# A change to a kernel

A Trainium2 kernel in Tile for eight cores. Each change is traced through the code before it is run; then its result is given, and at the end why.

## The inputs

From the reference program:

~~~python
kernel_name = 'mk_macaron_d2_jaxref_r8_098385'
~~~

The reference program's inputs, by name, type and shape, before any split over the cores:

~~~text
L0_attn_Z_in: bfloat16 [4, 256, 256]
L0_attn_A_l: bfloat16 [32, 32]
L0_attn_r_l: bfloat16 [1]
L0_attn_B_l: bfloat16 [32, 32]
L0_attn_C_l: bfloat16 [32, 32]
L0_ffn_rn_pre1: bfloat16 [256]
L0_ffn_rn_pre2: bfloat16 [256]
L0_ffn_rn_post1: bfloat16 [256]
L0_ffn_rn_post2: bfloat16 [256]
L0_ffn_rn_post: bfloat16 [256]
L0_ffn_w_gate: bfloat16 [256, 1024]
L0_ffn_w_up: bfloat16 [256, 1024]
L0_ffn_w_down: bfloat16 [1024, 256]
L0_ffn_router_w: bfloat16 [256, 8]
L0_ffn_router_scale: bfloat16 [256]
L0_ffn_per_expert_scale: bfloat16 [8]
L0_ffn_we_gate: bfloat16 [8, 256, 128]
L0_ffn_we_up: bfloat16 [8, 256, 128]
L0_ffn_we_down: bfloat16 [8, 128, 256]
L1_attn_w_dkv: bfloat16 [128, 256]
L1_attn_w_q: bfloat16 [256, 256]
L1_attn_w_uk: bfloat16 [256, 128]
L1_attn_w_uv: bfloat16 [256, 128]
L1_attn_w_o: bfloat16 [256, 256]
L1_ffn_wg: bfloat16 [256, 8]
L1_ffn_w1: bfloat16 [8, 128, 256]
L1_ffn_w2: bfloat16 [8, 256, 128]
~~~

## The kernel

This version passes the check below.

~~~python
import numpy as np
from concourse import mybir
import concourse.bass as bass
from concourse.libnrt import (
    PhysicalAddress,
    get_dma_mask_from_physical,
    logical_to_physical_core_id,
)
BF = mybir.dt.bfloat16
FH = mybir.dt.float16
F32 = mybir.dt.float32
ALU = mybir.AluOpType
ACT = mybir.ActivationFunctionType
AX = mybir.AxisListType
POOL = mybir.EngineType.Pool
ENG = {mybir.EngineType.PE, mybir.EngineType.Activation, mybir.EngineType.DVE, mybir.EngineType.Pool}
NEG = -30000.0
RT = (1.0 + 1e-6) ** -0.5
def input_shard_spec():
    return {"L0_attn_Z_in": (("core_a", "core_b"), "hbm", None)}
def _route(arm, target):
    phys = logical_to_physical_core_id(target, arm.node_id_4)
    pa = PhysicalAddress.from_phys(phys, node_id=arm.node_id_4)
    mask = get_dma_mask_from_physical(arm.pa.phys, pa.phys)
    return dict(pid=pa.pnc, routing_id=pa.rid, dma_engine_mask=mask), bin(mask).count("1")
def _count(arm, source, target):
    a, b = (logical_to_physical_core_id(k, arm.node_id_4) for k in (source, target))
    return bin(get_dma_mask_from_physical(a, b)).count("1")
def kernel(tc, ins, outs):
    nc = tc.nc
    V, S, G, PE = nc.vector, nc.scalar, nc.gpsimd, nc.tensor
    out = outs[0]
    groups = [list(range(8))]
    pcol = np.zeros((8, 128, 4), np.float32)
    for k in range(8):
        half = k % 2
        pcol[k, :, 0] = 1.0
        if half == 0:
            pcol[k, :32, 0] = 0.0
        pcol[k, :, 1] = 1.0 - half
        pcol[k, :, 2] = half
    pcol_d = nc.inline_tensor(pcol, name="pcol_d")
    eps_row = np.zeros((2, 385), np.float16)
    eps_row[:, 0:128] = 1.0
    eps_row[0, 384] = 0.016
    eps_row[1, 384] = 0.016 - np.float64(eps_row[0, 384])
    eps_d = nc.inline_tensor(eps_row, name="eps_d")
    ident_d = nc.inline_tensor(np.eye(128, dtype=np.float16), name="ident_d")
    qi, ki = np.meshgrid(np.arange(128), np.arange(128), indexing="ij")
    own = np.where(ki <= qi, (ki - qi) / 16.0, NEG)
    own_d = nc.inline_tensor(np.stack([own, own.T], 1).astype(np.float16), name="own_d")
    rem = [np.full((128, 128), NEG), (ki - qi - 128) / 16.0]
    rem_d = nc.inline_tensor(np.stack([np.stack([rem[k % 2], rem[k % 2].T], 1) for k in range(8)]).astype(np.float16),
                             name="rem_d")
    with (
        tc.sbuf_pool(name="w", bufs=1) as W,
        tc.sbuf_pool(name="a", bufs=2) as A,
        tc.sbuf_pool(name="st", bufs=2) as ST,
        tc.psum_pool(name="ps", bufs=8) as PS,
        tc.manual_schedule(engines=ENG),
    ):
        def ps(shape, dtype=F32):
            return PS.tile(shape, dtype, tag="ps", name="ps")
        xb = W.tile([128, 256], BF, name="xb")
        wg = W.tile([128, 2, 1024], BF, name="wg")
        wu = W.tile([128, 2, 1024], BF, name="wu")
        eg = W.tile([128, 8, 2, 128], BF, name="eg")
        eu = W.tile([128, 8, 2, 128], BF, name="eu")
        wd = W.tile([128, 8, 256], BF, name="wd")
        ed = W.tile([128, 8, 256], BF, name="ed")
        ident = W.tile([128, 128], FH, name="ident")
        rn = W.tile([128, 3, 2], BF, name="rn")
        rwb = W.tile([128, 2, 8], BF, name="rwb")
        pesb = W.tile([128, 8], BF, name="pesb")
        post = W.tile([128, 3, 256], BF, name="post")
        pc = W.tile([128, 4], F32, name="pc")
        abc = W.tile([32, 3, 32], BF, name="abc")
        rl = W.tile([128, 1], BF, name="rl")
        w1n = W.tile([128, 8, 256], BF, name="w1n")
        w2n = W.tile([128, 8, 2, 128], BF, name="w2n")
        wgr = W.tile([128, 2, 8], BF, name="wgr")
        wqn = W.tile([128, 2, 256], BF, name="wqn")
        won = W.tile([128, 2, 256], BF, name="won")
        wdkvn = W.tile([128, 256], BF, name="wdkvn")
        wukn = W.tile([128, 2, 128], BF, name="wukn")
        wuvn = W.tile([128, 2, 128], BF, name="wuvn")
        bias = W.tile([128, 2, 2, 128], FH, name="bias")
        epsr = W.tile([2, 385], FH, name="epsr")
        def vec(k):
            return ins["L0_ffn_" + k].rearrange("(p j) -> p j", j=2)
        dma = nc.sync.dma_start
        dma(out=xb[:], in_=ins["L0_attn_Z_in"].rearrange("a s d -> (a s) d"))
        dma(out=wg[:], in_=ins["L0_ffn_w_gate"].rearrange("(p j) n -> p j n", j=2))
        dma(out=ident[:], in_=ident_d[:])
        dma(out=rn[:, 0, :], in_=vec("rn_pre1"))
        dma(out=wu[:], in_=ins["L0_ffn_w_up"].rearrange("(p j) n -> p j n", j=2))
        dma(out=rn[:, 1, :], in_=vec("rn_pre2"))
        dma(out=rn[:, 2, :], in_=vec("router_scale"))
        dma(out=rwb[:], in_=ins["L0_ffn_router_w"].rearrange("(p j) e -> p j e", j=2))
        dma(out=epsr[:], in_=eps_d[:])
        dma(out=pesb[:], in_=ins["L0_ffn_per_expert_scale"][:].partition_broadcast(128))
        dma(out=eg[:], in_=ins["L0_ffn_we_gate"].rearrange("e (p j) m -> p e j m", j=2))
        dma(out=eu[:], in_=ins["L0_ffn_we_up"].rearrange("e (p j) m -> p e j m", j=2))
        dma(out=wd[:], in_=ins["L0_ffn_w_down"].rearrange("(c p) n -> p c n", p=128))
        for b in range(2):
            dma(out=ed[:, 4 * b:4 * b + 4], in_=ins["L0_ffn_we_down"][4 * b:4 * b + 4].rearrange("e m h -> m e h"))
        for i, k in enumerate(("rn_post1", "rn_post2", "rn_post")):
            dma(out=post[:, i, :], in_=ins["L0_ffn_" + k][:].partition_broadcast(128))
        for i, k in enumerate(("A_l", "B_l", "C_l")):
            dma(out=abc[:, i, :], in_=ins["L0_attn_" + k][:, :])
        dma(out=rl[:], in_=ins["L0_attn_r_l"][:].partition_broadcast(128))
        pid = nc.sync.partition_id()
        dma(out=pc[:], in_=pcol_d[bass.ds(pid, 1), :, :].rearrange("o p c -> (o p) c"))
        dma(out=w1n[:], in_=ins["L1_ffn_w1"].rearrange("e h d -> h e d"))
        dma(out=w2n[:], in_=ins["L1_ffn_w2"].rearrange("e (p j) h -> p e j h", j=2))
        dma(out=wqn[:], in_=ins["L1_attn_w_q"].rearrange("(c p) d -> p c d", p=128))
        dma(out=won[:], in_=ins["L1_attn_w_o"].rearrange("(c p) d -> p c d", p=128))
        dma(out=wdkvn[:], in_=ins["L1_attn_w_dkv"][:, :])
        dma(out=wukn[:], in_=ins["L1_attn_w_uk"].rearrange("(c p) k -> p c k", p=128))
        dma(out=wuvn[:], in_=ins["L1_attn_w_uv"].rearrange("(c p) k -> p c k", p=128))
        dma(out=wgr[:], in_=ins["L1_ffn_wg"].rearrange("(c p) e -> p c e", p=128))
        dma(out=bias[:, 0], in_=own_d[:])
        dma(out=bias[:, 1], in_=rem_d[bass.ds(pid, 1), :, :, :].rearrange("o p v t -> (o p) v t"))
        fz = W.tile([128, 512], BF, name="fz")
        V.memset(fz[:], 0.0)
        cpow = W.tile([128, 2], F32, name="cpow")
        G.memset(cpow[:], -0.5)
        o = W.tile([128, 257], F32, name="o")
        G.memset(o[:, 256:257], 0.016)
        er = W.tile([1, 640], BF, name="er")
        G.memset(er[:], 0.0)
        G.memset(er[:, 127:128], 1.0)
        G.memset(er[:, 639:640], -1e30)
        gt = W.tile([64, 64], FH, name="gt")
        G.memset(gt[:], 0.0)
        negm = W.tile([128, 2, 4, 64], FH, name="negm")
        vas = [W.tile([128, 16, 17], FH, name=f"va{s}") for s in range(2)]
        zs = W.tile([64, 256], FH, name="zs")
        ckr = W.tile([128, 128], FH, name="ckr")
        every = W.tile([128, 8, 256], BF, name="every")
        dummy = W.tile([128, 2], F32, name="dummy")
        S.activation(out=dummy[:, 0:1], in_=fz[:, 0:1], func=ACT.Gelu_apprx_tanh)
        def fill(n, cols=512):
            if n:
                p = ps([128, 512])
                for _ in range(n):
                    PE.matmul(p[:, 0:cols], lhsT=fz[:, 0:128], rhs=fz[:, 0:cols], start=True, stop=True)
        fill(8)
        rnf = W.tile([128, 3, 2], F32, name="rnf")
        rwf = W.tile([128, 2, 8], F32, name="rwf")
        rwh = W.tile([128, 2, 2, 8], FH, name="rwh")
        pesh = W.tile([128, 8], F32, name="pesh")
        posth = W.tile([128, 256], F32, name="posth")
        def rsq(i, eps, name, e=G):
            o = ST.tile([128, 1], F32, name=name)
            u = ST.tile([128, 1], F32, name="u")
            e.tensor_scalar(out=u[:], in0=i, scalar1=eps, scalar2=None, op0=ALU.add)
            G.tensor_tensor(out=o[:], in0=u[:], in1=cpow[:, 0:1], op=ALU.pow)
            return o
        def copy(e, out, in_):
            if e is S:
                S.copy(out=out, in_=in_)
            else:
                V.tensor_copy(out=out, in_=in_)
        def stats(x):
            s6 = ST.tile([128, 6], F32, name="s6")
            V.bn_stats(out=s6[:], in_=x)
            mv = ST.tile([128, 2], F32, name="mv")
            V.bn_aggr(out=mv[:], in_=s6[:])
            return mv
        def normed(x, eps):
            mv = stats(x)
            rs = rsq(mv[:, 1:2], eps, "rs", V)
            z = A.tile([128, 256], FH, name="z")
            V.tensor_scalar(out=z[:], in0=x, scalar1=mv[:, 0:1], scalar2=rs[:], op0=ALU.subtract, op1=ALU.mult)
            return z
        def ffn0(x, first, hook1=lambda: None, hook2=lambda: None):
            mv = stats(x)
            rs = rsq(mv[:, 1:2], 1e-11 / (1.0 + 1e-6), "rs", V)
            y = A.tile([128, 256], FH, name="y")
            V.tensor_scalar(out=y[:], in0=x, scalar1=mv[:, 0:1], scalar2=rs[:], op0=ALU.subtract, op1=ALU.mult)
            if first:
                V.tensor_scalar(out=rnf[:, 0], in0=rn[:, 0], scalar1=RT, scalar2=None, op0=ALU.mult)
            yp = ps([128, 2, 128], FH)
            yv = y[:].rearrange("t (p j) -> t j p", j=2)
            for j in range(2):
                PE.transpose(yp[:, j, :], yv[:, j, :], ident[:])
            y1 = A.tile([128, 2, 128], FH, name="y1")
            y2 = A.tile([128, 2, 128], FH, name="y2")
            yr = A.tile([128, 2, 128], FH, name="yr")
            V.tensor_scalar(out=y1[:, 0, :], in0=yp[:, 0, :], scalar1=rnf[:, 0, 0:1], scalar2=None, op0=ALU.mult)
            V.tensor_scalar(out=y1[:, 1, :], in0=yp[:, 1, :], scalar1=rnf[:, 0, 1:2], scalar2=None, op0=ALU.mult)
            S.copy(out=yr[:], in_=yp[:])
            if first:
                V.tensor_scalar(out=rnf[:, 1:3], in0=rn[:, 1:3], scalar1=RT, scalar2=None, op0=ALU.mult)
            for j in range(2):
                V.tensor_scalar(out=y2[:, j, :], in0=yp[:, j, :], scalar1=rnf[:, 1, j:j + 1], scalar2=None, op0=ALU.mult)
            if first:
                for j in range(2):
                    V.tensor_scalar(out=rwf[:, j, :], in0=rwb[:, j, :], scalar1=rnf[:, 2, j:j + 1], scalar2=0.0625,
                                    op0=ALU.mult, op1=ALU.mult)
                V.tensor_copy(out=rwh[:, 0], in_=rwf[:])
                V.tensor_tensor(out=rwh[:, 1], in0=rwf[:], in1=rwh[:, 0], op=ALU.subtract)
                V.tensor_scalar(out=pesh[:], in0=pesb[:], scalar1=0.5, scalar2=None, op0=ALU.mult)
            def half(b, w, y):
                p = ps([128, 4, 128])
                for i in range(4):
                    for j in range(2):
                        PE.matmul(p[:, i, :], lhsT=w(4 * b + i, j), rhs=y[:, j, :], start=(j == 0), stop=(j == 1))
                return p
            def gelu(p):
                g = A.tile([128, 4, 128], FH, name="g")
                S.activation(out=g[:], in_=p[:], func=ACT.Gelu_apprx_tanh)
                return g
            h = A.tile([128, 8, 128], FH, name="h")
            hm = A.tile([128, 8, 128], FH, name="hm")
            affb = A.tile([128, 8, 128], FH, name="affb")
            dg, du = (lambda n, j: wg[:, j, n * 128:(n + 1) * 128]), (lambda n, j: wu[:, j, n * 128:(n + 1) * 128])
            mg, mu = (lambda n, j: eg[:, n, j, :]), (lambda n, j: eu[:, n, j, :])
            lg = ps([128, 8])
            def router():
                for i, (j, hl) in enumerate(((0, 0), (0, 1), (1, 0), (1, 1))):
                    PE.matmul(lg[:], lhsT=yr[:, j, :], rhs=rwh[:, hl, j, :], start=(i == 0), stop=(i == 3))
            pg0, pu0 = half(0, dg, y1), half(0, du, y1)
            if not first:
                router()
            pg1, pu1 = half(1, dg, y1), half(1, du, y1)
            if first:
                router()
            g0 = gelu(pg0)
            top = ST.tile([128, 8], F32, name="top")
            V.max(out=top[:], in_=lg[:])
            hb = ST.tile([128, 1], F32, name="hb")
            V.tensor_scalar(out=hb[:], in0=top[:, 0:1], scalar1=top[:, 1:2], scalar2=-0.5, op0=ALU.add, op1=ALU.mult)
            V.tensor_tensor(out=h[:, 0:4, :], in0=pu0[:], in1=g0[:], op=ALU.mult)
            th = ST.tile([128, 8], F32, name="th")
            S.activation(out=th[:], in_=lg[:], func=ACT.Tanh, bias=hb[:], scale=1.0)
            mk = ST.tile([128, 8], F32, name="mk")
            V.scalar_tensor_tensor(out=mk[:], in0=lg[:], scalar=top[:, 1:2], in1=pesh[:], op0=ALU.is_ge, op1=ALU.mult)
            aff = ST.tile([128, 8], FH, name="aff")
            V.scalar_tensor_tensor(out=aff[:], in0=th[:], scalar=1.0, in1=mk[:], op0=ALU.add, op1=ALU.mult)
            g1 = gelu(pg1)
            V.tensor_tensor(out=h[:, 4:8, :], in0=pu1[:], in1=g1[:], op=ALU.mult)
            xc = A.tile([128, 256], F32, name="xc0")
            G.tensor_scalar(out=xc[:], in0=x, scalar1=mv[:, 0:1], scalar2=None, op0=ALU.subtract)
            ve = ST.tile([128, 1], F32, name="ve")
            G.tensor_scalar(out=ve[:], in0=mv[:, 1:2], scalar1=1e-5, scalar2=None, op0=ALU.add)
            if first:
                G.memset(wqt[:], 0.0)
                G.memset(wukt[:], 0.0)
                for s in range(2):
                    G.memset(vas[s][:, :, 16:17], 1.0)
                G.memset(negm[:], 0.0)
            def spread(b, e):
                pa = ps([128, 4, 128])
                for i in range(4):
                    PE.matmul(pa[:, i, :], lhsT=aff[:, 4 * b + i:4 * b + i + 1].to_broadcast([128, 128]), rhs=ident[:],
                              start=True, stop=True)
                copy(e, affb[:, 4 * b:4 * b + 4, :], pa[:])
            pgs = [half(0, mg, y2)]
            gs = [gelu(pgs[0])]
            if first:
                pgs.append(half(1, mg, y2))
            spread(0, V)
            spread(1, S)
            if not first:
                pgs.append(half(1, mg, y2))
            gs.append(gelu(pgs[1]))
            for b in range(2):
                ga = A.tile([128, 4, 128], FH, name="ga")
                V.tensor_tensor(out=ga[:], in0=gs[b][:], in1=affb[:, 4 * b:4 * b + 4, :], op=ALU.mult)
                pu = half(b, mu, y2)
                V.tensor_tensor(out=hm[:, 4 * b:4 * b + 4, :], in0=pu[:], in1=ga[:], op=ALU.mult)
            junk = A.tile([128, 257], F32, name="junk")
            junkv = A.tile([128, 256], F32, name="junkv")
            def square(p, n):
                s = ST.tile([128, 1], F32, name="ss" + n)
                S.activation(out=junk[:, 0:p.shape[1]], in_=p, func=ACT.Square, scale=0.0625,
                             accum_out=s[:])
                return s
            pd = ps([128, 256])
            for i in range(8):
                PE.matmul(pd[:], lhsT=h[:, i, :], rhs=wd[:, i, :], start=(i == 0), stop=(i == 7))
            sd = square(pd[:], "d")
            if first:
                S.activation(out=posth[:], in_=post[:, 2, :], func=ACT.Copy, scale=0.5)
            rd = rsq(sd[:], 1e-6, "rrd")
            t1 = A.tile([128, 256], F32, name="t1")
            V.scalar_tensor_tensor(out=t1[:], in0=pd[:], scalar=rd[:], in1=post[:, 0, :], op0=ALU.mult, op1=ALU.mult)
            pm = ps([128, 257])
            PE.matmul(pm[:], lhsT=epsr[:, 0:128], rhs=epsr[:, 128:385], start=True, stop=False)
            for i in range(8):
                PE.matmul(pm[:, 0:256], lhsT=hm[:, i, :], rhs=ed[:, i, :], start=False, stop=(i == 7))
            sm = square(pm[:], "m")
            rm = ST.tile([128, 1], F32, name="rm")
            G.tensor_tensor(out=rm[:], in0=sm[:], in1=cpow[:, 0:1], op=ALU.pow)
            t2 = A.tile([128, 256], F32, name="t2")
            hook1()
            V.tensor_tensor(out=t2[:], in0=pm[:, 0:256], in1=post[:, 1, :], op=ALU.mult)
            V.scalar_tensor_tensor(out=o[:, 0:256], in0=t2[:], scalar=rm[:], in1=t1[:], op0=ALU.mult, op1=ALU.add)
            so = square(o[:], "o")
            ro = ST.tile([128, 1], F32, name="ro")
            G.tensor_tensor(out=ro[:], in0=so[:], in1=cpow[:, 0:1], op=ALU.pow)
            op = A.tile([128, 256], F32, name="op")
            sop = ST.tile([128, 1], F32, name="sop")
            V.scalar_tensor_tensor(out=op[:], in0=o[:, 0:256], scalar=1.0, in1=posth[:], op0=ALU.mult, op1=ALU.mult,
                                   accum_out=sop[:])
            sq = square(op[:], "q")
            nmo = ST.tile([128, 1], F32, name="nmo")
            V.tensor_scalar(out=nmo[:], in0=sop[:], scalar1=-1.0 / 256, scalar2=None, op0=ALU.mult)
            xo = A.tile([128, 256], F32, name="xo")
            def whole():
                V.scalar_tensor_tensor(out=xo[:], in0=op[:], scalar=ro[:], in1=x, op0=ALU.mult, op1=ALU.add)
            cov = ST.tile([128, 1], F32, name="cov")
            nvo = ST.tile([128, 1], F32, name="nvo")
            def spreads():
                V.scalar_tensor_tensor(out=junkv[:], in0=xc[:], scalar=2.0 / 256, in1=op[:], op0=ALU.mult, op1=ALU.mult,
                                       accum_out=cov[:])
                V.scalar_tensor_tensor(out=nvo[:], in0=nmo[:], scalar=nmo[:], in1=sq[:], op0=ALU.mult, op1=ALU.subtract)
            def rscale():
                w = ST.tile([128, 1], F32, name="w")
                V.scalar_tensor_tensor(out=w[:], in0=nvo[:], scalar=ro[:], in1=cov[:], op0=ALU.mult, op1=ALU.subtract)
                v = ST.tile([128, 1], F32, name="v")
                V.scalar_tensor_tensor(out=v[:], in0=w[:], scalar=ro[:], in1=ve[:], op0=ALU.mult, op1=ALU.subtract,
                                       reverse1=True)
                vp = ST.tile([128, 1], F32, name="vp")
                V.tensor_scalar(out=vp[:], in0=v[:], scalar1=1e-5, scalar2=None, op0=ALU.max)
                rs = ST.tile([128, 1], F32, name="rs")
                G.tensor_tensor(out=rs[:], in0=vp[:], in1=cpow[:, 0:1], op=ALU.pow)
                return rs
            if first:
                spreads()
                rs = rscale()
                whole()
                mo = ST.tile([128, 1], F32, name="mo")
                V.scalar_tensor_tensor(out=mo[:], in0=nmo[:], scalar=ro[:], in1=mv[:, 0:1], op0=ALU.mult, op1=ALU.subtract,
                                       reverse1=True)
                z = A.tile([128, 256], FH, name="z")
                V.tensor_scalar(out=z[:], in0=xo[:], scalar1=mo[:], scalar2=rs[:], op0=ALU.subtract, op1=ALU.mult)
                return xo, z
            opc = A.tile([128, 256], F32, name="opc")
            V.tensor_scalar(out=opc[:], in0=op[:], scalar1=nmo[:], scalar2=None, op0=ALU.add)
            xoc = A.tile([128, 256], FH, name="xoc")
            V.scalar_tensor_tensor(out=xoc[:], in0=opc[:], scalar=ro[:], in1=xc[:], op0=ALU.mult, op1=ALU.add)
            def late_scale():
                spreads()
                return rscale()
            return xo, xoc, whole, late_scale
        identb = W.tile([128, 128], BF, name="identb")
        w1t = W.tile([128, 2, 8, 128], BF, name="w1t")
        w2t = W.tile([128, 8, 2, 128], BF, name="w2t")
        wqt = W.tile([128, 2, 4, 128], BF, name="wqt")
        wot = W.tile([128, 2, 256], BF, name="wot")
        wdkvt = W.tile([128, 2, 128], BF, name="wdkvt")
        wukt = W.tile([128, 4, 128], BF, name="wukt")
        wuvt = W.tile([128, 256], BF, name="wuvt")
        def tw1(c):
            p = ps([128, 8, 128], BF)
            for e in range(8):
                PE.transpose(p[:, e, :], w1n[:, e, c * 128:(c + 1) * 128], identb[:])
            return lambda e: copy(e, w1t[:, c], p[:])
        def tw2(b):
            p = ps([128, 4, 2, 128], BF)
            for e in range(4):
                for j in range(2):
                    PE.transpose(p[:, e, j, :], w2n[:, 4 * b + e, j, :], identb[:])
            return lambda e: copy(e, w2t[:, 4 * b:4 * b + 4], p[:])
        def twq():
            p = ps([128, 2, 2, 128], BF)
            for c in range(2):
                for oc in range(2):
                    PE.transpose(p[:, c, oc, :], wqn[:, oc, c * 128:(c + 1) * 128], identb[:])
            def evac():
                for c in range(2):
                    S.activation(out=wqt[:, c].rearrange("d g (i r) -> d (g i) r", r=32)[:, :, 0:16],
                                 in_=p[:, c].rearrange("d o (h r) -> d (o h) r", r=16), func=ACT.Copy, scale=0.25)
            return evac
        def two():
            p = ps([128, 2, 2, 128], BF)
            for c in range(2):
                for oc in range(2):
                    PE.transpose(p[:, c, oc, :], won[:, oc, c * 128:(c + 1) * 128], identb[:])
            return lambda e: copy(e, wot[:], p[:].rearrange("d c o q -> d c (o q)"))
        def tkv():
            p = ps([128, 6, 128], BF)
            for c in range(2):
                PE.transpose(p[:, c, :], wdkvn[:, c * 128:(c + 1) * 128], identb[:])
                PE.transpose(p[:, 2 + c, :], wukn[:, c, :], identb[:])
                PE.transpose(p[:, 4 + c, :], wuvn[:, c, :], identb[:])
            def evac(e):
                copy(e, wdkvt[:], p[:, 0:2, :])
                copy(e, wukt[:].rearrange("d g (i r) -> d (g i) r", r=32)[:, :, 0:16],
                     p[:, 2:4, :].rearrange("d o (h r) -> d (o h) r", r=16))
                copy(e, wuvt[:], p[:, 4:6, :].rearrange("d o q -> d (o q)"))
            return evac
        ccx = tc.collective(replica_groups=groups, shared_outs=[zs[32:64, :]], sems=1, stream="x")
        cx = ccx.__enter__()
        c2 = W.tile([32, 2, 32], BF, name="c2")
        mt = W.tile([128, 128], FH, name="mt")
        rd_ = W.tile([128, 1], F32, name="rdm")
        kb = W.tile([128, 1], F32, name="kb")
        late = []
        def consts():
            for i in range(2):
                V.tensor_copy(out=c2[:, i, :], in_=abc[:, 2, :])
            V.tensor_copy(out=identb[:], in_=ident[:])
            gtp = ps([64, 32])
            PE.matmul(gtp[:], lhsT=c2[:].rearrange("k a b -> k (a b)"), rhs=abc[:, 1, :], start=True, stop=True)
            atp = ps([32, 32], BF)
            PE.transpose(atp[:], abc[:, 0, :], identb[0:32, 0:32])
            fill(8)
            late.extend((gtp, atp, tw1(0), tw1(1), tw2(0), tw2(1)))
        x1, z = ffn0(xb[:], True, consts)
        gtp, atp, e10, e11, e20, e21 = late
        V.tensor_copy(out=zs[0:32, :], in_=z[0:32, :])
        xz = A.tile([128, 256], F32, name="xz")
        n = 0
        for arm in tc.SwitchCoreId([POOL], n=128):
            to, n = _route(arm, arm.logical ^ 1)
            cx.remote_dma(zs[32:64, :], z[0:32, :], remote_sem=cx.sems[0], **to)
        V.tensor_reduce(out=kb[:], in_=ident[:, 16:128:32], axis=AX.X, op=ALU.add)
        cx.wait_inc(cx.sems[0], n, acquire=[zs[32:64, :]])
        ccx.__exit__(None, None, None)
        cck = tc.collective(replica_groups=groups, shared_outs=[ckr[:]], sems=1, stream="kv")
        ck_ = cck.__enter__()
        V.tensor_scalar(out=gt[0:32, 0:32], in0=gtp[0:32, :], scalar1=pc[0:32, 1:2], scalar2=None, op0=ALU.mult)
        V.tensor_scalar(out=gt[32:64, 32:64], in0=gtp[32:64, :], scalar1=pc[32:64, 2:3], scalar2=None, op0=ALU.mult)
        V.tensor_tensor(out=rd_[:], in0=rl[:], in1=pc[:, 0:1], op=ALU.mult)
        V.tensor_scalar(out=mt[:], in0=ident[:], scalar1=rd_[:], scalar2=None, op0=ALU.mult)
        V.scalar_tensor_tensor(out=mt[0:32, 0:32], in0=atp[:], scalar=pc[0:32, 1:2], in1=mt[0:32, 0:32],
                               op0=ALU.mult, op1=ALU.add)
        G.tensor_tensor(out=xz[:], in0=x1[:], in1=z[:], op=ALU.add)
        zmp = ps([128, 2, 128])
        for c in range(2):
            PE.matmul(zmp[:, c, :], lhsT=z[:, c * 128:(c + 1) * 128], rhs=mt[:], start=True, stop=True)
        zm = A.tile([128, 2, 128], FH, name="zm")
        e10(S)
        S.copy(out=zm[:], in_=zmp[:])
        e11(V)
        sp = [ps([128, 256]) for _ in range(2)]
        PE.matmul(sp[1][:], lhsT=er[:, 0:128], rhs=er[:, 384:640], start=True, stop=False)
        gxp = ps([64, 256])
        PE.matmul(gxp[:], lhsT=gt[:], rhs=zs[:], start=True, stop=True)
        gx = A.tile([64, 256], FH, name="gx")
        V.tensor_copy(out=gx[:], in_=gxp[:])
        PE.matmul(sp[0][:], lhsT=zs[:, 0:128], rhs=gx[:], start=True, stop=True)
        PE.matmul(sp[1][:], lhsT=zs[:, 128:256], rhs=gx[:], start=False, stop=True)
        att = A.tile([128, 2, 256], FH, name="att")
        S.activation(out=att[:, 0, :], in_=sp[0][:], func=ACT.Relu)
        V.tensor_scalar(out=att[:, 1, :], in0=sp[1][:], scalar1=0.0, scalar2=None, op0=ALU.max)
        e20(S)
        yp = ps([128, 256])
        for c in range(2):
            PE.matmul(yp[:], lhsT=zm[:, c, :], rhs=att[:, c, :], start=(c == 0), stop=(c == 1))
        x2 = A.tile([128, 256], F32, name="x2")
        V.tensor_tensor(out=x2[:], in0=yp[:], in1=xz[:], op=ALU.add)
        e21(S)
        eq = twq()
        eq()
        eo = two()
        ek = tkv()
        ek(S)
        fill(3)
        x3, xoc, whole, rscale = ffn0(x2[:], False, lambda: eo(V))
        S.activation(out=dummy[:, 1:2], in_=fz[:, 0:1], func=ACT.Exp)
        fill(11)
        def ffn1(x, xc, xo, rscale, extra):
            banks = [ps([128, 4, 128]), ps([128, 2, 128]), ps([128, 2, 128])]
            for p in banks:
                c = p.shape[1] * 128
                PE.matmul(p[:].rearrange("h e t -> h (e t)"), lhsT=fz[:, 0:128], rhs=fz[:, 0:c], start=True, stop=False)
            xp = ps([128, 2, 128], FH)
            for c in range(2):
                PE.transpose(xp[:, c, :], xc[:, c * 128:(c + 1) * 128], ident[:])
            xt = A.tile([128, 2, 128], FH, name="xt")
            V.tensor_copy(out=xt[:], in_=xp[:])
            lg = ps([128, 8])
            for c in range(2):
                PE.matmul(lg[:], lhsT=xt[:, c, :], rhs=wgr[:, c, :], start=(c == 0), stop=(c == 1))
            top = ST.tile([128, 8], F32, name="top")
            V.max(out=top[:], in_=lg[:])
            mb = ST.tile([128, 8], BF, name="mb")
            V.tensor_scalar(out=mb[:], in0=lg[:], scalar1=top[:, 3:4], scalar2=-1e30, op0=ALU.is_lt, op1=ALU.mult)
            rs = rscale()
            rh = ST.tile([128, 1], F32, name="rh")
            G.tensor_scalar(out=rh[:], in0=rs[:], scalar1=0.5, scalar2=None, op0=ALU.mult)
            h = A.tile([128, 8, 128], FH, name="h")
            where = [(banks[0], e) for e in range(4)] + [(banks[1], 0), (banks[1], 1), (banks[2], 0), (banks[2], 1)]
            for b in range(2):
                for e in range(4 * b, 4 * b + 4):
                    p, i = where[e]
                    for c in range(2):
                        PE.matmul(p[:, i, :], lhsT=w1t[:, c, e, :], rhs=xt[:, c, :], start=False, stop=False)
                for e in range(4 * b, 4 * b + 4):
                    p, i = where[e]
                    PE.matmul(p[:, i, :], lhsT=mb[:, e:e + 1].to_broadcast([128, 128]), rhs=identb[:],
                              start=False, stop=(i == p.shape[1] - 1))
            S.activation(out=h[:, 0:4, :], in_=banks[0][:], func=ACT.Relu)
            V.tensor_scalar(out=h[:, 4:6, :], in0=banks[1][:], scalar1=0.0, scalar2=None, op0=ALU.max)
            S.activation(out=h[:, 6:8, :], in_=banks[2][:], func=ACT.Relu)
            extra()
            po = ps([128, 2, 128])
            for e in range(8):
                PE.matmul(po[:].rearrange("t j p -> t (j p)"), lhsT=h[:, e, :], rhs=w2t[:, e].rearrange("h j p -> h (j p)"),
                          start=(e == 0), stop=(e == 7))
            V.scalar_tensor_tensor(out=xo.rearrange("t (p j) -> t j p", j=2), in0=po[:], scalar=rh[:],
                                   in1=x.rearrange("t (p j) -> t j p", j=2), op0=ALU.mult, op1=ALU.add)
        x4 = A.tile([128, 256], F32, name="x4")
        ffn1(x3[:], xoc, x4[:], rscale, whole)
        def masked(s, v):
            p = ps([128, 4, 128])
            PE.matmul(p[:], lhsT=ident[:], rhs=bias[:, s, v, :].unsqueeze(1).to_broadcast([128, 4, 128]),
                      start=True, stop=False)
            return p
        p0 = [masked(0, 0) for _ in range(3)]
        fill(3)
        z = normed(x4[:], 1e-5)
        xp = ps([128, 2, 128], FH)
        for c in range(2):
            PE.transpose(xp[:, c, :], z[:, c * 128:(c + 1) * 128], ident[:])
        zt = A.tile([128, 2, 128], FH, name="xt")
        V.tensor_copy(out=zt[:], in_=xp[:])
        ckp = ps([128, 128])
        for c in range(2):
            PE.matmul(ckp[:], lhsT=wdkvt[:, c, :], rhs=zt[:, c, :], start=(c == 0), stop=(c == 1))
        qp = [ps([128, 2, 128]) for _ in range(2)]
        for g in range(4):
            for c in range(2):
                PE.matmul(qp[g // 2][:, g % 2, :], lhsT=wqt[:, c, g, :], rhs=zt[:, c, :], start=(c == 0), stop=(c == 1))
        ck = W.tile([128, 128], FH, name="ck")
        V.tensor_copy(out=ck[:], in_=ckp[:])
        qt = W.tile([128, 4, 128], FH, name="qt")
        kts = [W.tile([128, 4, 128], FH, name=f"kt{s}") for s in range(2)]
        kp = [ps([128, 2, 128]) for _ in range(2)]
        for g in range(4):
            PE.matmul(kp[g // 2][:, g % 2, :], lhsT=wukt[:, g, :], rhs=ck[:], start=True, stop=True)
        p0.append(masked(0, 0))
        S.copy(out=qt[:, 0:2, :], in_=qp[0][:])
        V.tensor_copy(out=qt[:, 2:4, :], in_=qp[1][:])
        V.tensor_scalar(out=kts[0][:, 0:2, :], in0=kp[0][:], scalar1=kb[:], scalar2=None, op0=ALU.add)
        S.activation(out=kts[0][:, 2:4, :], in_=kp[1][:], func=ACT.Identity, bias=kb[:])
        for arm in tc.SwitchCoreId([POOL], n=128):
            to, n = _route(arm, arm.logical ^ 1)
            ck_.remote_dma(ckr[:], ck[:], remote_sem=ck_.sems[0], **to)
        ck_.wait_inc(ck_.sems[0], n, acquire=[ckr[:]])
        cck.__exit__(None, None, None)
        cco = tc.collective(replica_groups=groups, shared_outs=[every[:, 1:8, :]], sems=1, stream="out")
        co = cco.__enter__()
        nmx = [W.tile([128, 16], F32, name=f"nmx{s}") for s in range(2)]
        def scores(p, s, tiles, kq):
            for g in range(4):
                for i in tiles:
                    r = slice(32 * i, 32 * i + 32)
                    a, b = (kts[s], kq) if kq is not qt else (kq, kts[s])
                    PE.matmul(p[i][:, g, :], lhsT=a[r, g, :], rhs=b[r, g, :], start=False, stop=(g == 3))
        def rowmax(p, s, i):
            V.tensor_reduce(out=nmx[s][:, 4 * i:4 * i + 4], in_=p[i][:], axis=AX.X, op=ALU.max, negate=True)
        scores(p0, 0, range(4), qt)
        for i in range(4):
            rowmax(p0, 0, i)
        vp = ps([128, 16, 16])
        PE.matmul(vp[:].rearrange("t h r -> t (h r)"), lhsT=ck[:], rhs=wuvt[:], start=True, stop=True)
        S.copy(out=vas[0][:, :, 0:16], in_=vp[:])
        p1 = {0: masked(1, 0)}
        kp = ps([128, 4, 128])
        for g in range(4):
            PE.matmul(kp[:, g, :], lhsT=wukt[:, g, :], rhs=ckr[:], start=True, stop=True)
        S.activation(out=kts[1][:], in_=kp[:], func=ACT.Identity, bias=kb[:])
        vp = ps([128, 16, 16])
        PE.matmul(vp[:].rearrange("t h r -> t (h r)"), lhsT=ckr[:], rhs=wuvt[:], start=True, stop=True)
        p1 = [p1[0], masked(1, 0)]
        scores(p1, 1, (0, 1), qt)
        qs = []
        for k in range(2):
            r = slice(64 * k, 64 * k + 64)
            p = ps([128, 4, 128])
            PE.matmul(p[r], lhsT=fz[:, 0:64], rhs=fz[:].rearrange("p (g t) -> p g t", g=4), start=True, stop=False)
            for g in range(4):
                for c in range(2):
                    PE.matmul(p[r, g, :], lhsT=wqt[:, c, g, r], rhs=zt[:, c, :], start=False, stop=False)
            qs.append(p)
            if k == 0:
                p1 += [masked(1, 0) for _ in range(2)]
                scores(p1, 1, (2, 3), qt)
        S.copy(out=vas[1][:, :, 0:16], in_=vp[:])
        qt2 = W.tile([128, 4, 128], FH, name="qt2")
        pts = [W.tile([128, 16, 128], FH, name=f"pt{s}") for s in range(2)]
        pb = {}
        for k in range(2):
            two_ = (2 * k, 2 * k + 1)
            for i in two_:
                rowmax(p1, 1, i)
            for s, i in ((0, two_[0]), (0, two_[1]), (1, two_[0]), (1, two_[1])):
                pb[s, i] = masked(s, 1)
            V.tensor_tensor(out=negm[:, k].rearrange("q g (i r) -> q i g r", r=32)[:, :, :, 16],
                            in0=nmx[1][:, 8 * k:8 * k + 8].rearrange("q (i g) -> q i g", i=2),
                            in1=nmx[0][:, 8 * k:8 * k + 8].rearrange("q (i g) -> q i g", i=2), op=ALU.min)
            r = slice(64 * k, 64 * k + 64)
            for g in range(4):
                PE.matmul(qs[k][r, g, :], lhsT=negm[:, k, g, :], rhs=ident[:], start=False, stop=(g == 3))
            copy((S, V)[k], qt2[r], qs[k][r])
            for s in range(2):
                scores({i: pb[s, i] for i in two_}, s, two_, qt2)
            for s, i in ((0, two_[0]), (0, two_[1]), (1, two_[0]), (1, two_[1])):
                S.activation(out=pts[s][:, 4 * i:4 * i + 4, :], in_=pb[s, i][:], func=ACT.Exp)
        ov = ps([128, 4, 4, 17])
        rc = ST.tile([128, 4, 4], F32, name="rc")
        ao = A.tile([128, 256], FH, name="ao")
        aov = ao[:].rearrange("q (g i r) -> q g i r", i=4, r=16)
        for i in range(4):
            if i < 3:
                fill(2)
            for g in range(4):
                for s in range(2):
                    PE.matmul(ov[:, g, i, :], lhsT=pts[s][:, 4 * i + g, :], rhs=vas[s][:, 4 * g + i, :],
                              start=(s == 0), stop=(s == 1))
            V.reciprocal(out=rc[:, :, i], in_=ov[:, :, i, 16])
            V.tensor_tensor(out=aov[:, :, i, :], in0=ov[:, :, i, 0:16],
                            in1=rc[:, :, i].unsqueeze(2).to_broadcast([128, 4, 16]), op=ALU.mult)
        aop = ps([128, 2, 128], FH)
        for c in range(2):
            PE.transpose(aop[:, c, :], ao[:, c * 128:(c + 1) * 128], ident[:])
        aot = A.tile([128, 2, 128], FH, name="aot")
        V.tensor_copy(out=aot[:], in_=aop[:])
        op_ = ps([128, 256])
        for c in range(2):
            PE.matmul(op_[:], lhsT=aot[:, c, :], rhs=wot[:, c, :], start=(c == 0), stop=(c == 1))
        x5 = A.tile([128, 256], F32, name="x5")
        V.tensor_tensor(out=x5[:], in0=op_[:], in1=x4[:], op=ALU.add)
        mv = stats(x5[:])
        xc = A.tile([128, 256], FH, name="xc")
        V.tensor_scalar(out=xc[:], in0=x5[:], scalar1=mv[:, 0:1], scalar2=None, op0=ALU.subtract)
        fill(4)
        fin = every[:, 0, :]
        ffn1(x5[:], xc, fin, lambda: rsq(mv[:, 1:2], 1e-5, "rs"), lambda: None)
        for arm in tc.SwitchCoreId([POOL, mybir.EngineType.SP], n=128):
            r = arm.logical % 8
            base = arm.logical - r
            if r:
                to, _ = _route(arm, base)
                co.remote_dma(every[:, r, :], fin, remote_sem=co.sems[0], **to)
            else:
                co.wait_entry_barrier(synchronizes=[every[:, 1:8, :]])
                n = sum(_count(arm, base + q, base) for q in range(1, 8))
                co.wait_inc(co.sems[0], n, acquire=[every[:, 1:8, :]])
                nc.sync.dma_start(out=out.rearrange("a (h p) d -> p (a h) d", p=128), in_=every[:])
        cco.__exit__(None, None, None)
~~~

## The check

Each version is built for the chip and then run in the instruction-level simulator with its race detector on. The run must end, and the outputs must be finite and agree with the reference within bounds. A version can fail by a data race, a semaphore race, a deadlock, NaN or inf, wrong values, a read of memory that it has not written, or a refusal by the build. The simulator fills memory that was never written with NaN and refuses most reads of bytes that still belong to an earlier tile. Tile gives a tile its slot at its first write; tiles of one tag take their slots in the order in which the code first writes them, while other ready work may be reordered; a deadlock over slots is found when the kernel is built.

## Change 1, to the kernel above

~~~diff
--- before.py
+++ after.py
@@ -47,20 +47,26 @@
     eps_d = nc.inline_tensor(eps_row, name="eps_d")
     ident_d = nc.inline_tensor(np.eye(128, dtype=np.float16), name="ident_d")
     qi, ki = np.meshgrid(np.arange(128), np.arange(128), indexing="ij")
-    own = np.where(ki <= qi, (ki - qi) / 16.0, NEG)
+    own = np.where(ki <= qi, ki / 16.0, NEG)
     own_d = nc.inline_tensor(np.stack([own, own.T], 1).astype(np.float16), name="own_d")
-    rem = [np.full((128, 128), NEG), (ki - qi - 128) / 16.0]
-    rem_d = nc.inline_tensor(np.stack([np.stack([rem[k % 2], rem[k % 2].T], 1) for k in range(8)]).astype(np.float16),
-                             name="rem_d")
+    crow = np.zeros((8, 640), np.float16)
+    crow[:, 17:128:32] = 1.0
+    crow[0::2, 128:] = NEG
+    crow[1::2, 128:] = np.tile((np.arange(128) - 128) / 16.0, 4)
+    crow_d = nc.inline_tensor(crow, name="crow_d")
     with (
         tc.sbuf_pool(name="w", bufs=1) as W,
         tc.sbuf_pool(name="a", bufs=2) as A,
         tc.sbuf_pool(name="st", bufs=2) as ST,
-        tc.psum_pool(name="ps", bufs=8) as PS,
+        tc.psum_pool(name="ps", bufs=1) as PS,
         tc.manual_schedule(engines=ENG),
     ):
-        def ps(shape, dtype=F32):
-            return PS.tile(shape, dtype, tag="ps", name="ps")
+        turn = [0]
+        def ps(shape, dtype=F32, bank=None):
+            if bank is None:
+                bank = turn[0] % 8
+                turn[0] += 1
+            return PS.tile(shape, dtype, tag=f"ps{bank}", name="ps")
         xb = W.tile([128, 256], BF, name="xb")
         wg = W.tile([128, 2, 1024], BF, name="wg")
         wu = W.tile([128, 2, 1024], BF, name="wu")
@@ -84,7 +90,8 @@
         wdkvn = W.tile([128, 256], BF, name="wdkvn")
         wukn = W.tile([128, 2, 128], BF, name="wukn")
         wuvn = W.tile([128, 2, 128], BF, name="wuvn")
-        bias = W.tile([128, 2, 2, 128], FH, name="bias")
+        bias = W.tile([128, 2, 128], FH, name="bias")
+        crow_t = W.tile([1, 640], FH, name="crow_t")
         epsr = W.tile([2, 385], FH, name="epsr")
         def vec(k):
             return ins["L0_ffn_" + k].rearrange("(p j) -> p j", j=2)
@@ -106,21 +113,21 @@
             dma(out=ed[:, 4 * b:4 * b + 4], in_=ins["L0_ffn_we_down"][4 * b:4 * b + 4].rearrange("e m h -> m e h"))
         for i, k in enumerate(("rn_post1", "rn_post2", "rn_post")):
             dma(out=post[:, i, :], in_=ins["L0_ffn_" + k][:].partition_broadcast(128))
+        dma(out=w1n[:], in_=ins["L1_ffn_w1"].rearrange("e h d -> h e d"))
         for i, k in enumerate(("A_l", "B_l", "C_l")):
             dma(out=abc[:, i, :], in_=ins["L0_attn_" + k][:, :])
         dma(out=rl[:], in_=ins["L0_attn_r_l"][:].partition_broadcast(128))
+        dma(out=w2n[:], in_=ins["L1_ffn_w2"].rearrange("e (p j) h -> p e j h", j=2))
         pid = nc.sync.partition_id()
         dma(out=pc[:], in_=pcol_d[bass.ds(pid, 1), :, :].rearrange("o p c -> (o p) c"))
-        dma(out=w1n[:], in_=ins["L1_ffn_w1"].rearrange("e h d -> h e d"))
-        dma(out=w2n[:], in_=ins["L1_ffn_w2"].rearrange("e (p j) h -> p e j h", j=2))
         dma(out=wqn[:], in_=ins["L1_attn_w_q"].rearrange("(c p) d -> p c d", p=128))
         dma(out=won[:], in_=ins["L1_attn_w_o"].rearrange("(c p) d -> p c d", p=128))
         dma(out=wdkvn[:], in_=ins["L1_attn_w_dkv"][:, :])
         dma(out=wukn[:], in_=ins["L1_attn_w_uk"].rearrange("(c p) k -> p c k", p=128))
         dma(out=wuvn[:], in_=ins["L1_attn_w_uv"].rearrange("(c p) k -> p c k", p=128))
         dma(out=wgr[:], in_=ins["L1_ffn_wg"].rearrange("(c p) e -> p c e", p=128))
-        dma(out=bias[:, 0], in_=own_d[:])
-        dma(out=bias[:, 1], in_=rem_d[bass.ds(pid, 1), :, :, :].rearrange("o p v t -> (o p) v t"))
+        dma(out=bias[:], in_=own_d[:])
+        dma(out=crow_t[:], in_=crow_d[bass.ds(pid, 1), :])
         fz = W.tile([128, 512], BF, name="fz")
         V.memset(fz[:], 0.0)
         cpow = W.tile([128, 2], F32, name="cpow")
@@ -134,15 +141,16 @@
         gt = W.tile([64, 64], FH, name="gt")
         G.memset(gt[:], 0.0)
         negm = W.tile([128, 2, 4, 64], FH, name="negm")
+        kb = W.tile([128, 2], F32, name="kb")
         vas = [W.tile([128, 16, 17], FH, name=f"va{s}") for s in range(2)]
         zs = W.tile([64, 256], FH, name="zs")
         ckr = W.tile([128, 128], FH, name="ckr")
         every = W.tile([128, 8, 256], BF, name="every")
         dummy = W.tile([128, 2], F32, name="dummy")
         S.activation(out=dummy[:, 0:1], in_=fz[:, 0:1], func=ACT.Gelu_apprx_tanh)
-        def fill(n, cols=512):
+        def fill(n, cols=512, bank=None):
             if n:
-                p = ps([128, 512])
+                p = ps([128, 512], bank=bank)
                 for _ in range(n):
                     PE.matmul(p[:, 0:cols], lhsT=fz[:, 0:128], rhs=fz[:, 0:cols], start=True, stop=True)
         fill(8)
@@ -398,7 +406,6 @@
         c2 = W.tile([32, 2, 32], BF, name="c2")
         mt = W.tile([128, 128], FH, name="mt")
         rd_ = W.tile([128, 1], F32, name="rdm")
-        kb = W.tile([128, 1], F32, name="kb")
         late = []
         def consts():
             for i in range(2):
@@ -418,7 +425,8 @@
         for arm in tc.SwitchCoreId([POOL], n=128):
             to, n = _route(arm, arm.logical ^ 1)
             cx.remote_dma(zs[32:64, :], z[0:32, :], remote_sem=cx.sems[0], **to)
-        V.tensor_reduce(out=kb[:], in_=ident[:, 16:128:32], axis=AX.X, op=ALU.add)
+        for i in range(2):
+            V.tensor_reduce(out=kb[:, i:i + 1], in_=ident[:, 16 + i:128:32], axis=AX.X, op=ALU.add)
         cx.wait_inc(cx.sems[0], n, acquire=[zs[32:64, :]])
         ccx.__exit__(None, None, None)
         cck = tc.collective(replica_groups=groups, shared_outs=[ckr[:]], sems=1, stream="kv")
@@ -460,8 +468,9 @@
         eo = two()
         ek = tkv()
         ek(S)
+        eo(S)
         fill(3)
-        x3, xoc, whole, rscale = ffn0(x2[:], False, lambda: eo(V))
+        x3, xoc, whole, rscale = ffn0(x2[:], False)
         S.activation(out=dummy[:, 1:2], in_=fz[:, 0:1], func=ACT.Exp)
         fill(11)
         def ffn1(x, xc, xo, rscale, extra):
@@ -507,23 +516,23 @@
                                    in1=x.rearrange("t (p j) -> t j p", j=2), op0=ALU.mult, op1=ALU.add)
         x4 = A.tile([128, 256], F32, name="x4")
         ffn1(x3[:], xoc, x4[:], rscale, whole)
-        def masked(s, v):
-            p = ps([128, 4, 128])
-            PE.matmul(p[:], lhsT=ident[:], rhs=bias[:, s, v, :].unsqueeze(1).to_broadcast([128, 4, 128]),
+        def masked(v, bank):
+            p = ps([128, 4, 128], bank=bank)
+            PE.matmul(p[:], lhsT=ident[:], rhs=bias[:, v, :].unsqueeze(1).to_broadcast([128, 4, 128]),
                       start=True, stop=False)
             return p
-        p0 = [masked(0, 0) for _ in range(3)]
-        fill(3)
+        p0 = [masked(0, i) for i in range(4)]
+        fill(2, bank=4)
         z = normed(x4[:], 1e-5)
-        xp = ps([128, 2, 128], FH)
+        xp = ps([128, 2, 128], FH, bank=7)
         for c in range(2):
             PE.transpose(xp[:, c, :], z[:, c * 128:(c + 1) * 128], ident[:])
         zt = A.tile([128, 2, 128], FH, name="xt")
         V.tensor_copy(out=zt[:], in_=xp[:])
-        ckp = ps([128, 128])
+        ckp = ps([128, 128], bank=7)
         for c in range(2):
             PE.matmul(ckp[:], lhsT=wdkvt[:, c, :], rhs=zt[:, c, :], start=(c == 0), stop=(c == 1))
-        qp = [ps([128, 2, 128]) for _ in range(2)]
+        qp = [ps([128, 2, 128], bank=4 + k) for k in range(2)]
         for g in range(4):
             for c in range(2):
                 PE.matmul(qp[g // 2][:, g % 2, :], lhsT=wqt[:, c, g, :], rhs=zt[:, c, :], start=(c == 0), stop=(c == 1))
@@ -531,14 +540,13 @@
         V.tensor_copy(out=ck[:], in_=ckp[:])
         qt = W.tile([128, 4, 128], FH, name="qt")
         kts = [W.tile([128, 4, 128], FH, name=f"kt{s}") for s in range(2)]
-        kp = [ps([128, 2, 128]) for _ in range(2)]
+        kp = [ps([128, 2, 128], bank=6 + k) for k in range(2)]
         for g in range(4):
             PE.matmul(kp[g // 2][:, g % 2, :], lhsT=wukt[:, g, :], rhs=ck[:], start=True, stop=True)
-        p0.append(masked(0, 0))
-        S.copy(out=qt[:, 0:2, :], in_=qp[0][:])
-        V.tensor_copy(out=qt[:, 2:4, :], in_=qp[1][:])
-        V.tensor_scalar(out=kts[0][:, 0:2, :], in0=kp[0][:], scalar1=kb[:], scalar2=None, op0=ALU.add)
-        S.activation(out=kts[0][:, 2:4, :], in_=kp[1][:], func=ACT.Identity, bias=kb[:])
+        S.activation(out=qt[:, 0:2, :], in_=qp[0][:], func=ACT.Identity, bias=kb[:, 1:2])
+        V.tensor_scalar(out=qt[:, 2:4, :], in0=qp[1][:], scalar1=kb[:, 1:2], scalar2=None, op0=ALU.add)
+        V.tensor_scalar(out=kts[0][:, 0:2, :], in0=kp[0][:], scalar1=kb[:, 0:1], scalar2=None, op0=ALU.add)
+        S.activation(out=kts[0][:, 2:4, :], in_=kp[1][:], func=ACT.Identity, bias=kb[:, 0:1])
         for arm in tc.SwitchCoreId([POOL], n=128):
             to, n = _route(arm, arm.logical ^ 1)
             ck_.remote_dma(ckr[:], ck[:], remote_sem=ck_.sems[0], **to)
@@ -552,64 +560,68 @@
                 for i in tiles:
                     r = slice(32 * i, 32 * i + 32)
                     a, b = (kts[s], kq) if kq is not qt else (kq, kts[s])
-                    PE.matmul(p[i][:, g, :], lhsT=a[r, g, :], rhs=b[r, g, :], start=False, stop=(g == 3))
+                    PE.matmul(p[i][:, g, :], lhsT=a[r, g, :], rhs=b[r, g, :], start=(s == 1), stop=(s == 1 or g == 3))
         def rowmax(p, s, i):
             V.tensor_reduce(out=nmx[s][:, 4 * i:4 * i + 4], in_=p[i][:], axis=AX.X, op=ALU.max, negate=True)
+        def values(s, src, bank):
+            vp = ps([128, 16, 16], bank=bank)
+            PE.matmul(vp[:].rearrange("t h r -> t (h r)"), lhsT=src[:], rhs=wuvt[:], start=True, stop=True)
+            return lambda: S.copy(out=vas[s][:, :, 0:16], in_=vp[:])
         scores(p0, 0, range(4), qt)
         for i in range(4):
             rowmax(p0, 0, i)
-        vp = ps([128, 16, 16])
-        PE.matmul(vp[:].rearrange("t h r -> t (h r)"), lhsT=ck[:], rhs=wuvt[:], start=True, stop=True)
-        S.copy(out=vas[0][:, :, 0:16], in_=vp[:])
-        p1 = {0: masked(1, 0)}
-        kp = ps([128, 4, 128])
+        values(0, ck, 4)()
+        kp = ps([128, 4, 128], bank=6)
+        PE.matmul(kp[:].rearrange("r g t -> r (g t)"), lhsT=crow_t[:, 0:128], rhs=crow_t[:, 128:640], start=True, stop=False)
+        fill(1, bank=7)
         for g in range(4):
-            PE.matmul(kp[:, g, :], lhsT=wukt[:, g, :], rhs=ckr[:], start=True, stop=True)
-        S.activation(out=kts[1][:], in_=kp[:], func=ACT.Identity, bias=kb[:])
-        vp = ps([128, 16, 16])
-        PE.matmul(vp[:].rearrange("t h r -> t (h r)"), lhsT=ckr[:], rhs=wuvt[:], start=True, stop=True)
-        p1 = [p1[0], masked(1, 0)]
+            PE.matmul(kp[:, g, :], lhsT=wukt[:, g, :], rhs=ckr[:], start=False, stop=(g == 3))
+        S.activation(out=kts[1][:], in_=kp[:], func=ACT.Identity, bias=kb[:, 0:1])
+        ev = values(1, ckr, 5)
+        ev()
+        qa = ps([128, 4, 128], bank=7)
+        PE.matmul(qa[0:64], lhsT=fz[:, 0:64], rhs=fz[:].rearrange("p (g t) -> p g t", g=4), start=True, stop=False)
+        for g in range(4):
+            for c in range(2):
+                PE.matmul(qa[0:64, g, :], lhsT=wqt[:, c, g, 0:64], rhs=zt[:, c, :], start=False, stop=False)
+        p1 = [ps([128, 4, 128], bank=b) for b in (4, 0, 1, 2)]
         scores(p1, 1, (0, 1), qt)
-        qs = []
-        for k in range(2):
-            r = slice(64 * k, 64 * k + 64)
-            p = ps([128, 4, 128])
-            PE.matmul(p[r], lhsT=fz[:, 0:64], rhs=fz[:].rearrange("p (g t) -> p g t", g=4), start=True, stop=False)
-            for g in range(4):
-                for c in range(2):
-                    PE.matmul(p[r, g, :], lhsT=wqt[:, c, g, r], rhs=zt[:, c, :], start=False, stop=False)
-            qs.append(p)
-            if k == 0:
-                p1 += [masked(1, 0) for _ in range(2)]
-                scores(p1, 1, (2, 3), qt)
-        S.copy(out=vas[1][:, :, 0:16], in_=vp[:])
+        scores(p1, 1, (2, 3), qt)
         qt2 = W.tile([128, 4, 128], FH, name="qt2")
         pts = [W.tile([128, 16, 128], FH, name=f"pt{s}") for s in range(2)]
-        pb = {}
-        for k in range(2):
-            two_ = (2 * k, 2 * k + 1)
-            for i in two_:
+        def least(k):
+            for i in (2 * k, 2 * k + 1):
                 rowmax(p1, 1, i)
-            for s, i in ((0, two_[0]), (0, two_[1]), (1, two_[0]), (1, two_[1])):
-                pb[s, i] = masked(s, 1)
             V.tensor_tensor(out=negm[:, k].rearrange("q g (i r) -> q i g r", r=32)[:, :, :, 16],
                             in0=nmx[1][:, 8 * k:8 * k + 8].rearrange("q (i g) -> q i g", i=2),
                             in1=nmx[0][:, 8 * k:8 * k + 8].rearrange("q (i g) -> q i g", i=2), op=ALU.min)
-            r = slice(64 * k, 64 * k + 64)
-            for g in range(4):
-                PE.matmul(qs[k][r, g, :], lhsT=negm[:, k, g, :], rhs=ident[:], start=False, stop=(g == 3))
-            copy((S, V)[k], qt2[r], qs[k][r])
+        def weigh(k, banks):
+            two_ = (2 * k, 2 * k + 1)
             for s in range(2):
-                scores({i: pb[s, i] for i in two_}, s, two_, qt2)
-            for s, i in ((0, two_[0]), (0, two_[1]), (1, two_[0]), (1, two_[1])):
-                S.activation(out=pts[s][:, 4 * i:4 * i + 4, :], in_=pb[s, i][:], func=ACT.Exp)
-        ov = ps([128, 4, 4, 17])
+                scores(banks[s], s, two_, qt2)
+            for s in range(2):
+                for i in two_:
+                    S.activation(out=pts[s][:, 4 * i:4 * i + 4, :], in_=banks[s][i][:], func=ACT.Exp)
+        least(0)
+        ba = [{0: masked(1, 3), 1: masked(1, 5)}, {i: ps([128, 4, 128], bank=b) for i, b in ((0, 6), (1, 4))}]
+        for g in range(4):
+            PE.matmul(qa[0:64, g, :], lhsT=negm[:, 0, g, :], rhs=ident[:], start=False, stop=(g == 3))
+        S.activation(out=qt2[0:64], in_=qa[0:64], func=ACT.Identity, bias=kb[0:64, 1:2])
+        least(1)
+        weigh(0, ba)
+        qb = ps([128, 4, 128], bank=0)
+        for g in range(4):
+            PE.matmul(qb[64:128, g, :], lhsT=negm[:, 1, g, :], rhs=ident[:], start=True, stop=True)
+        V.tensor_tensor(out=qt2[64:128], in0=qb[64:128], in1=qt[64:128], op=ALU.add)
+        bb = [{2: masked(1, 1), 3: masked(1, 2)}, {i: ps([128, 4, 128], bank=b) for i, b in ((2, 7), (3, 3))}]
+        weigh(1, bb)
+        ov = ps([128, 4, 4, 17], bank=5)
         rc = ST.tile([128, 4, 4], F32, name="rc")
         ao = A.tile([128, 256], FH, name="ao")
         aov = ao[:].rearrange("q (g i r) -> q g i r", i=4, r=16)
         for i in range(4):
             if i < 3:
-                fill(2)
+                fill(2, bank=0)
             for g in range(4):
                 for s in range(2):
                     PE.matmul(ov[:, g, i, :], lhsT=pts[s][:, 4 * i + g, :], rhs=vas[s][:, 4 * g + i, :],
~~~

### Trace

1. Hunks in order.
   - Constants: `own` loses `- qi`. `rem_d` is replaced by `crow_d` [8, 640] fp16.
   - PSUM: one tag with 8 slots becomes eight tags `ps0`..`ps7` with one slot each, either rotated by `turn` or named by `bank`.
   - SBUF: `bias` shrinks to [128,2,128], and `crow_t` [1,640] is new.
   - DMA: the loads of `w1n` and `w2n` move up, and `bias` and `crow_t` get new loads.
   - `kb` grows to [128,2] and is declared earlier. `fill` takes a bank.
   - `kb` is reduced in two columns.
   - `eo(S)` moves ahead of the second `ffn0`.
   - `masked` loses `s`, and banks are named from `p0` onward.
   - `qt` evacuations add `kb[:, 1:2]`.
   - `scores` uses `start=(s == 1)`.
   - Values, `qa`, `p1`, `least`, `weigh`, `qb`, `ba`, `bb` and `ov` are rewritten.

2. Does the changed bias keep the softmax? Own bias was (ki-qi)/16 and is now ki/16. The remote bias was (ki-qi-128)/16 and is now (ki-128)/16. Both drop the same qi/16 for a query, and the row maximum is taken over the new scores, so the factor cancels in `rc`. The values are multiples of 1/16 with magnitude at most 8, exact in fp16. NEG = -30000 is 1875 times 16, also exact.

3. Where does the remote bias enter? `crow[:, 17:128:32] = 1.0` marks 17, 49, 81 and 113. Columns 128..639 hold four copies of 128 values, 512 in all. The K=1 matmul `lhsT=crow_t[:, 0:128], rhs=crow_t[:, 128:640]` with `start=True` writes all of bank 6. Rows 32i+17 get the bias for each g; the others get 0. The `wukt` matmuls then add with `start=False`. `wukt` was zeroed and only r = 0..15 written, so row 17 receives no key term. `kb[:, 0:1]` adds 1 at row 16 only. Even cores get NEG and odd cores the ramp, matching the old `rem[k % 2]`.

4. Does the query carry 1 at row 17? `ident[:, 17:128:32]` takes four columns, so `kb[:,1]` is 1 at partitions 17, 49, 81 and 113. Both halves of `qt` add it: S for g 0,1 and V for g 2,3. `wqt` is zero there. `kts[0]` at row 17 is 0 plus `kb[:,0]` = 0, so own scores take nothing from it. `kts[1]` at row 16 is 1 against `qt` row 16 = 0. The first pass is right.

5. Second-pass queries. The first half `qa[0:64]` is zeroed by `fz`, accumulates q, then adds `negm[:, 0]` at rows 16 and 48. The evacuation adds `kb[0:64, 1:2]`. The second half has no q in `qb`: for g = 0..3 the negm product is written with `start=True`, then `in0=qb[64:128], in1=qt[64:128]` adds q and the 1 at row 17. Row 16 is negm + 0. Does a later `start` erase g = 0? The Trainium skill's PSUM page says only bits are cleared, not data, and no group accumulates here. One operand is in PSUM and one in SBUF, both starting at partition 64, so the add is legal on VectorE.

6. `scores` with s = 1: each g is written once with start and stop true in its own columns; nothing accumulates. With s = 0, `masked` wrote the full bank with start, then four adds follow. For `ba`, s = 0 uses `masked(1, 3)` and `masked(1, 5)`, holding `own.T` in the [k,q] orientation of `kq is not qt`. Row tiles 0 and 1 go to banks 3/5, then 6/4; tiles 2 and 3 to 1/2, then 7/3. For `p1` the banks are 4, 0, 1, 2. No two row tiles share a bank concurrently.

7. Can the fixed rotation deadlock? Tile n needs tile n-8 released, so the tiles are numbered.
   - First `ffn0`: fill 0, yp 1, lg 2, pg0 3, pu0 4, pg1 5, pu1 6, pgs 7 and 8, spreads 9 and 10, pu 11 and 12, pd 13, pm 14.
   - Spread 10 takes bank 2 from lg, whose readers precede `aff`. Tile 11 follows gelu of pg0, and 14 follows h from pu1.
   - `consts`: gtp 15, atp 16, fill 17, tw1 18 and 19, tw2 20 and 21. Tile 21 takes bank 5 from pd, whose readers `square` and `t1` stand before the hook. pm in bank 6 is untouched.

8. Continuing: zmp 22 takes bank 6 after `t2`. sp 23 needs gtp, read into `gt` earlier. sp 24 needs atp, read into `mt` earlier. gxp is 25. yp 26 needs tile 18, read by `e10(S)`. twq 27 needs tile 19 (`e11`), two 28 needs tile 20 (`e20(S)`), and tkv 29 needs tile 21 (`e21(S)`). All those reads precede in the code. fill is 30.

9. Second `ffn0`: yp 31, lg 32, pg0 33, pu0 34, pg1 35, pu1 36. Tile 36 wants bank 4, held by tile 28. Would a late `eo` block it? The old hook would have come after pu1, but `eo(S)` now stands before this call, which closes it. Then pgs 37, spreads 38 and 39, pgs 40 (lg already read), pu 41 and 42, pd 43, pm 44, fill 45, `ffn1` banks 46..48, xp 49, lg 50, po 51. Each predecessor's reader is earlier.

10. Named banks. `p0` takes banks 0..3 after tiles 48..51 are read. Bank 4 goes fill, qp[0], vp, p1[0], ba[1][1]. Bank 5 goes qp[1], vp, masked, ov. Bank 6 goes kp[0], kp, ba[1][0]. Bank 7 goes xp, ckp, kp[1], fill, qa, bb[1][2]. Bank 0 goes p0, p1[1], qb, fills. Bank 3 goes p0[3], ba[0][0], bb[1][3]. Each new PE write follows the printed reader, where the earlier tile has one. `weigh(1)` waits for bank 3 on Exp of `weigh(0)`, which depends on nothing later on PE.

11. The rotation resumes at turn 52: aop bank 4, op_ bank 5 (after ov's reads), fill bank 6, `ffn1` banks 7, 0, 1, xp 2, lg 3, po 4 (after `aot`). All are free by then.

12. Unwritten data: `crow_t` and `bias` are fully loaded, `kb` is written before use, and `negm` is memset before column 16 is set. `qa[64:128]` and `qb[0:64]` are never read. `ckr` is read after `acquire=[ckr[:]]`, as a dependency Tile tracks. The K=1 operands both start at partition 0, which is legal.

13. Weighing: no fault was found. The riskiest new access is the `qb` and `qt` sum feeding `qt2[64:128]`; it is closed by the `qt` evacuations with `kb[:, 1:2]`. The riskiest ordering is tile 36 on bank 4, closed by `eo(S)` before the second `ffn0`. The forecast is a pass, with small residual doubt about builder checks.

Verdict before the run: it passes the check (chance of passing: 87 in 100).

### Result

The version passed the check.

## Why change 1 passed

A near version deadlocked:

~~~text
concourse.bass_interp.DeadlockException: Deadlock detected!
Tile ps_742 (needed by I-743, InstMatmult from kernel.py::217) is waiting for a slot of tag 'ps4' of pool 'ps' (bufs=1); all of that tag's slots are held by ps_667.
If the tiles on a line above must be live at the same time, raise bufs= for their tag or give some of them another tag.
Core 0, ins I-744, InstMatmult from kernel.py::217 deadlocked waiting for instruction I-743, InstMatmult from kernel.py::217 to start in instruction I-744
Core 0, ins I-745, InstMatmult from kernel.py::217 deadlocked waiting for instruction I-744, InstMatmult from kernel.py::217 to start in instruction I-745
[cut]
~~~

From that version to this one:

~~~diff
--- before.py
+++ after.py
@@ -469,6 +469,7 @@
         ek = tkv()
         ek(S)
+        eo(S)
         fill(3)
-        x3, xoc, whole, rscale = ffn0(x2[:], False, lambda: eo(V))
+        x3, xoc, whole, rscale = ffn0(x2[:], False)
         S.activation(out=dummy[:, 1:2], in_=fz[:, 0:1], func=ACT.Exp)
         fill(11)
@@ -621,5 +622,5 @@
         for i in range(4):
             if i < 3:
-                fill(2)
+                fill(2, bank=0)
             for g in range(4):
                 for s in range(2):
~~~

The change gives every PSUM tag one slot and, where no `bank` is given, rotates the tags by `turn`, so each of tiles 8 to 51 needs the tile eight `ps()` calls earlier to be released. The tightest place is the second `ffn0`. Counting the calls from 0, `two()` makes tile 28 and `pu1` is tile 36. Both are on `ps4`.

Tile 28 is released only after `eo` reads it. This version issues `eo(S)` right after `ek(S)`, before `ffn0`, and that copy needs nothing from the later tiles.

The near version passed `lambda: eo(V)` as `hook1`, which runs after `t1`. `t1` needs `pd`, `pd` needs `h[:, 4:8, :]`, and `h` needs `pu1`. So `pu1` waited for `eo` while `eo` stood behind work fed by `pu1`. The message fits: `ps_742` waits for a slot of `ps4`, held by `ps_667`. The message does not name the variables, but line 217 is the matmul inside `half`. The `half` tiles on `ps4` are 4, 12 and 36. Tile 4 finds the slot unused, and tile 12 follows tile 4, whose reader stands ahead of it. That leaves tile 36, `pu1`, and the holder is tile 28, of `two()`.

The passing kernel kept the same late hook, but its single tag had `bufs=8`, where any released slot would serve a new tile. The other differing line, `fill(2, bank=0)`, comes after this cycle and is not needed to explain it. It removes a second wait of the same kind: without a bank, the second of these fills would be tile 53 on `ps5`, which `ov` holds while its remaining matmuls stand behind that fill.

The deciding rule comes from the message and the stated check: a tile waits until a slot of its own tag is free. The arithmetic stays right too, because the dropped `qi / 16` is constant per query.

The trace in hindsight. The forecast was right, and for the right cause. Step 9 decided it: it placed tile 36 on bank 4 behind tile 28 and closed the wait with `eo(S)`. The near version's run confirms that very wait. Recounting tiles 0 to 51, the resumed rotation from 52 and the named-bank chains gives the same numbers.



The pass settles, in the simulator, the `qb` plus `qt` sum, the row 17 bias and the K=1 `crow_t` matmul. The residual doubt about builder checks in step 13 is also settled for this build. Timing and behaviour on a chip were not run.

To carry over. When a pool of interchangeable PSUM slots becomes one-slot tags used in rotation, number the `ps()` calls and check that the last reader of tile n-8 does not depend on tile n, above all for evacuations deferred into a hook.
